# Reordering of the pair-product matmul turns into a second-chunk pass followed by a first-chunk pass, with the buffer-reuse waits moved to match

A Trainium2 kernel in raw Bass, reviewed for correctness before it was run.

## The reference

~~~python
import numpy as np
import jax
import jax.numpy as jnp
def _softmax(x, axis=-1):
    return jax.nn.softmax(x, axis=axis)
def _gelu(x):
    return jax.nn.gelu(x, approximate=True)
def _silu(x):
    return jax.nn.silu(x)
def _sigmoid(x):
    return jax.nn.sigmoid(x)
def _layernorm(x, axis=-1, eps=1e-05):
    m = jnp.mean(x, axis=axis, keepdims=True)
    v = jnp.var(x, axis=axis, keepdims=True)
    return (x - m) / jnp.sqrt(v + eps)
def _scatter_add(tgt, idx, src, axis=0):
    return tgt.at[idx].add(src)
def _segment_sum(src, seg, n):
    return jax.ops.segment_sum(src, seg, n)
kernel_name = 'mk_dlrm_tower_d1_rec_r8_7ae8a9'
def setup_inputs(seed: int=0):
    np.random.seed(seed)
    _w = jnp.asarray
    def _rec_inputs():
        import jax
        import jax.numpy as jnp
        _tk = jax.random.key(seed)
        dense_ctx = jax.random.normal(jax.random.fold_in(_tk, 190), (512, 16), jnp.float32)
        ids = jnp.stack([jax.random.randint(jax.random.fold_in(_tk, 200 + f), (512,), 0, v, jnp.int32) for f, v in enumerate([1250, 1000, 1000, 12500, 12500, 125000, 12500, 125000, 1250, 1000, 1000, 1000, 125000, 125000, 12500, 1250, 1000, 125000, 1000, 1000, 1000, 125000, 12500, 125000, 12500, 12500])], axis=1)
        tbl_0 = 0.05 * jax.random.normal(jax.random.fold_in(_tk, 500 + 0), (1250, 32), jnp.float32)
        tbl_1 = 0.05 * jax.random.normal(jax.random.fold_in(_tk, 500 + 1), (1000, 32), jnp.float32)
        tbl_2 = 0.05 * jax.random.normal(jax.random.fold_in(_tk, 500 + 2), (1000, 32), jnp.float32)
        tbl_3 = 0.05 * jax.random.normal(jax.random.fold_in(_tk, 500 + 3), (12500, 32), jnp.float32)
        tbl_4 = 0.05 * jax.random.normal(jax.random.fold_in(_tk, 500 + 4), (12500, 32), jnp.float32)
        tbl_5 = 0.05 * jax.random.normal(jax.random.fold_in(_tk, 500 + 5), (125000, 32), jnp.float32)
        tbl_6 = 0.05 * jax.random.normal(jax.random.fold_in(_tk, 500 + 6), (12500, 32), jnp.float32)
        tbl_7 = 0.05 * jax.random.normal(jax.random.fold_in(_tk, 500 + 7), (125000, 32), jnp.float32)
        tbl_8 = 0.05 * jax.random.normal(jax.random.fold_in(_tk, 500 + 8), (1250, 32), jnp.float32)
        tbl_9 = 0.05 * jax.random.normal(jax.random.fold_in(_tk, 500 + 9), (1000, 32), jnp.float32)
        tbl_10 = 0.05 * jax.random.normal(jax.random.fold_in(_tk, 500 + 10), (1000, 32), jnp.float32)
        tbl_11 = 0.05 * jax.random.normal(jax.random.fold_in(_tk, 500 + 11), (1000, 32), jnp.float32)
        tbl_12 = 0.05 * jax.random.normal(jax.random.fold_in(_tk, 500 + 12), (125000, 32), jnp.float32)
        tbl_13 = 0.05 * jax.random.normal(jax.random.fold_in(_tk, 500 + 13), (125000, 32), jnp.float32)
        tbl_14 = 0.05 * jax.random.normal(jax.random.fold_in(_tk, 500 + 14), (12500, 32), jnp.float32)
        tbl_15 = 0.05 * jax.random.normal(jax.random.fold_in(_tk, 500 + 15), (1250, 32), jnp.float32)
        tbl_16 = 0.05 * jax.random.normal(jax.random.fold_in(_tk, 500 + 16), (1000, 32), jnp.float32)
        tbl_17 = 0.05 * jax.random.normal(jax.random.fold_in(_tk, 500 + 17), (125000, 32), jnp.float32)
        tbl_18 = 0.05 * jax.random.normal(jax.random.fold_in(_tk, 500 + 18), (1000, 32), jnp.float32)
        tbl_19 = 0.05 * jax.random.normal(jax.random.fold_in(_tk, 500 + 19), (1000, 32), jnp.float32)
        tbl_20 = 0.05 * jax.random.normal(jax.random.fold_in(_tk, 500 + 20), (1000, 32), jnp.float32)
        tbl_21 = 0.05 * jax.random.normal(jax.random.fold_in(_tk, 500 + 21), (125000, 32), jnp.float32)
        tbl_22 = 0.05 * jax.random.normal(jax.random.fold_in(_tk, 500 + 22), (12500, 32), jnp.float32)
        tbl_23 = 0.05 * jax.random.normal(jax.random.fold_in(_tk, 500 + 23), (125000, 32), jnp.float32)
        tbl_24 = 0.05 * jax.random.normal(jax.random.fold_in(_tk, 500 + 24), (12500, 32), jnp.float32)
        tbl_25 = 0.05 * jax.random.normal(jax.random.fold_in(_tk, 500 + 25), (12500, 32), jnp.float32)
        _rk = jax.random.fold_in(_tk, 7)
        W_top1 = 0.0606339 * jax.random.normal(jax.random.fold_in(_tk, 801), (272, 512), jnp.float32)
        W_top2 = 0.0441942 * jax.random.normal(jax.random.fold_in(_tk, 802), (512, 256), jnp.float32)
        W_top3 = 0.0625 * jax.random.normal(jax.random.fold_in(_tk, 803), (256, 1), jnp.float32)
        b_top1 = jnp.zeros((512,), jnp.float32)
        b_top2 = jnp.zeros((256,), jnp.float32)
        return (dense_ctx, ids, tbl_0, tbl_1, tbl_2, tbl_3, tbl_4, tbl_5, tbl_6, tbl_7, tbl_8, tbl_9, tbl_10, tbl_11, tbl_12, tbl_13, tbl_14, tbl_15, tbl_16, tbl_17, tbl_18, tbl_19, tbl_20, tbl_21, tbl_22, tbl_23, tbl_24, tbl_25, W_top1, b_top1, W_top2, b_top2, W_top3)
    dense_ctx, ids, tbl_0, tbl_1, tbl_2, tbl_3, tbl_4, tbl_5, tbl_6, tbl_7, tbl_8, tbl_9, tbl_10, tbl_11, tbl_12, tbl_13, tbl_14, tbl_15, tbl_16, tbl_17, tbl_18, tbl_19, tbl_20, tbl_21, tbl_22, tbl_23, tbl_24, tbl_25, W_top1, b_top1, W_top2, b_top2, W_top3 = _rec_inputs()
    def _L0_rec_setup():
        import jax, jax.numpy as jnp
        import numpy as np
        M_FIELDS = 26
        H1 = 128
        H2 = 128
        BATCH = 256
        EMB_K = 32
        def _cin_layer(x_prev, x0, W, b):
            return jnp.einsum('bik,bjk,hij->bhk', x_prev, x0, W) + b[None, :, None]
        key = jax.random.key(seed)
        k0, k1, k2, k3, k4 = jax.random.split(key, 5)
        inputs = jax.random.normal(k0, (BATCH, M_FIELDS, EMB_K), dtype=jnp.float32)
        W1 = jax.random.normal(k1, (H1, M_FIELDS, M_FIELDS), dtype=jnp.float32) * 0.05
        b1 = jax.random.normal(k2, (H1,), dtype=jnp.float32) * 0.05
        W2 = jax.random.normal(k3, (H2, H1, M_FIELDS), dtype=jnp.float32) * 0.05
        b2 = jax.random.normal(k4, (H2,), dtype=jnp.float32) * 0.05
        return {'inputs': inputs, 'W1': W1, 'b1': b1, 'W2': W2, 'b2': b2}
    _L0_rec_all = _L0_rec_setup()
    _L0_rec_in = {k: v for k, v in _L0_rec_all.items() if k in ('W1', 'b1', 'W2', 'b2')}
    del _L0_rec_all
    return {'dense_ctx': dense_ctx, 'ids': ids, 'tbl_0': tbl_0, 'tbl_1': tbl_1, 'tbl_2': tbl_2, 'tbl_3': tbl_3, 'tbl_4': tbl_4, 'tbl_5': tbl_5, 'tbl_6': tbl_6, 'tbl_7': tbl_7, 'tbl_8': tbl_8, 'tbl_9': tbl_9, 'tbl_10': tbl_10, 'tbl_11': tbl_11, 'tbl_12': tbl_12, 'tbl_13': tbl_13, 'tbl_14': tbl_14, 'tbl_15': tbl_15, 'tbl_16': tbl_16, 'tbl_17': tbl_17, 'tbl_18': tbl_18, 'tbl_19': tbl_19, 'tbl_20': tbl_20, 'tbl_21': tbl_21, 'tbl_22': tbl_22, 'tbl_23': tbl_23, 'tbl_24': tbl_24, 'tbl_25': tbl_25, 'W_top1': W_top1, 'b_top1': b_top1, 'W_top2': W_top2, 'b_top2': b_top2, 'W_top3': W_top3, 'L0_rec_W1': _L0_rec_in['W1'], 'L0_rec_b1': _L0_rec_in['b1'], 'L0_rec_W2': _L0_rec_in['W2'], 'L0_rec_b2': _L0_rec_in['b2']}
def reference(dense_ctx, ids, tbl_0, tbl_1, tbl_2, tbl_3, tbl_4, tbl_5, tbl_6, tbl_7, tbl_8, tbl_9, tbl_10, tbl_11, tbl_12, tbl_13, tbl_14, tbl_15, tbl_16, tbl_17, tbl_18, tbl_19, tbl_20, tbl_21, tbl_22, tbl_23, tbl_24, tbl_25, W_top1, b_top1, W_top2, b_top2, W_top3, L0_rec_W1, L0_rec_b1, L0_rec_W2, L0_rec_b2):
    import jax
    import jax.numpy as jnp
    def _L0_rec_ref(inputs, W1, b1, W2, b2):
        import jax, jax.numpy as jnp
        import numpy as np
        M_FIELDS = 26
        H1 = 128
        H2 = 128
        BATCH = 256
        EMB_K = 32
        def _cin_layer(x_prev, x0, W, b):
            return jnp.einsum('bik,bjk,hij->bhk', x_prev, x0, W) + b[None, :, None]
        x1 = _cin_layer(inputs, inputs, W1, b1)
        x2 = _cin_layer(x1, inputs, W2, b2)
        res = jnp.concatenate([x1, x2], axis=1)
        return jnp.sum(res, axis=-1)
    e = jnp.stack([tbl_0[ids[:, 0]], tbl_1[ids[:, 1]], tbl_2[ids[:, 2]], tbl_3[ids[:, 3]], tbl_4[ids[:, 4]], tbl_5[ids[:, 5]], tbl_6[ids[:, 6]], tbl_7[ids[:, 7]], tbl_8[ids[:, 8]], tbl_9[ids[:, 9]], tbl_10[ids[:, 10]], tbl_11[ids[:, 11]], tbl_12[ids[:, 12]], tbl_13[ids[:, 13]], tbl_14[ids[:, 14]], tbl_15[ids[:, 15]], tbl_16[ids[:, 16]], tbl_17[ids[:, 17]], tbl_18[ids[:, 18]], tbl_19[ids[:, 19]], tbl_20[ids[:, 20]], tbl_21[ids[:, 21]], tbl_22[ids[:, 22]], tbl_23[ids[:, 23]], tbl_24[ids[:, 24]], tbl_25[ids[:, 25]]], axis=1)
    z = _L0_rec_ref(e, L0_rec_W1, L0_rec_b1, L0_rec_W2, L0_rec_b2)
    z = z.reshape(z.shape[0], -1)
    h = jnp.concatenate([z, dense_ctx], axis=1)
    h = jnp.maximum(h @ W_top1 + b_top1, 0.0)
    h = jnp.maximum(h @ W_top2 + b_top2, 0.0)
    y = h @ W_top3
    return y
_drawn_inputs = setup_inputs
def setup_inputs(seed=0):
    import zlib
    import numpy as np
    out = dict(_drawn_inputs(seed))
    spreads = {'b_top1': (0.0, 2.0), 'b_top2': (0.0, 0.8)}
    factors = {'tbl_0': 8.0,
     'tbl_1': 8.0,
     'tbl_2': 8.0,
     'tbl_3': 8.0,
     'tbl_4': 8.0,
     'tbl_5': 8.0,
     'tbl_6': 8.0,
     'tbl_7': 8.0,
     'tbl_8': 8.0,
     'tbl_9': 8.0,
     'tbl_10': 8.0,
     'tbl_11': 8.0,
     'tbl_12': 8.0,
     'tbl_13': 8.0,
     'tbl_14': 8.0,
     'tbl_15': 8.0,
     'tbl_16': 8.0,
     'tbl_17': 8.0,
     'tbl_18': 8.0,
     'tbl_19': 8.0,
     'tbl_20': 8.0,
     'tbl_21': 7.701,
     'tbl_22': 8.0,
     'tbl_23': 8.0,
     'tbl_24': 8.0,
     'tbl_25': 8.0,
     'L0_rec_W1': 8.0,
     'L0_rec_W2': 4.119,
     'dense_ctx': 5.77}
    for name, (base, spread) in spreads.items():
        noise = np.random.default_rng([zlib.crc32(name.encode()), seed]).standard_normal(out[name].shape)
        drawn = base * np.exp(spread * noise) if base else spread * noise
        out[name] = jnp.asarray(drawn.astype(out[name].dtype))
    for name, factor in factors.items():
        out[name] = (out[name] * factor).astype(out[name].dtype)
    return out
~~~

## The kernel before

This version passed the check below.

~~~python
import concourse.bass as bass
from concourse import mybir
from contextlib import ExitStack
P = 128
BATCH, FIELDS, EMB, HID = 512, 26, 32, 128
DENSE, TOP1, TOP2 = 16, 512, 256
TILES = BATCH // P
QUADS = P // EMB
STEPS = P // QUADS
def tri(m):
    return m * (m + 1) // 2
A, CUT = 14, 9
NB = FIELDS - A
AA0, BB0 = 1, 1 + tri(CUT)
ROWS0 = BB0 + tri(NB)
MID = tri(A) - tri(CUT)
ROWS1 = MID + A
PAIRS = ROWS0 + ROWS1
HALF = 64
SINGLES0, SINGLES1 = FIELDS + 1, FIELDS - CUT + 1
COLS = FIELDS + 2
SHORT = 5
LONG = SINGLES0 - SHORT
NEW = 6
SLOTS = SINGLES0 + NEW
UPPER = SHORT + NEW
Z1_ONE, Z1_MIX = 0, SLOTS
WSLOTS = SLOTS + 2
MIX = [(A, A + 8), (A + 8, FIELDS)]
MIX_ROWS = [8 * A, (NB - 8) * A + MID]
BBS = A * FIELDS
ONES = BBS + NB * NB
FW = ONES + 1
GROUPS = [(0, 9), (9, 14), (21, 26), (16, 21), (14, 16)]
NG = len(GROUPS)
TURN = 4
TURNS = STEPS // TURN
def bb_row(z):
    return BB0 + tri(FIELDS - 1 - z)
def slot(f):
    return f + 1
def mid_cols(c0, c1):
    out = []
    if c0 < 15:
        out.append((c0, min(c1, 15), c0 + SLOTS - 15, 0))
    if c1 > 15:
        out.append((max(c0, 15), c1, max(c0, 15) + 7, HALF))
    return out
def program(nc, ids, tables, dense, W1, b1, W2, b2, Wt1, bt1, Wt2, bt2, Wt3, y):
    f32, i32 = mybir.dt.float32, mybir.dt.int32
    ALU, ACT = mybir.AluOpType, mybir.ActivationFunctionType
    ctx = ExitStack()
    with ctx:
        def sb(name, shape, dt=f32):
            return ctx.enter_context(nc.sbuf_tensor(name, shape, dt))
        def ps(name):
            return ctx.enter_context(nc.psum_tensor(name, [P, 512], f32))
        def sem(name):
            return ctx.enter_context(nc.semaphore(name))
        idx = sb("idx", [P, TILES, FIELDS], i32)
        rows = sb("rows", [P, TILES, FIELDS * EMB])
        eT = sb("eT", [P, STEPS, FIELDS])
        DIAG = STEPS * COLS * QUADS
        region1 = sb("region1", [P, max(FIELDS * FW, STEPS * PAIRS + DIAG)])
        F = region1[:, 0:FIELDS * FW].rearrange("p (j n) -> p j n", n=FW)
        pairs = [sb("pairs", [P, STEPS, PAIRS])[:, :, :],
                 region1[:, 0:STEPS * PAIRS].rearrange("p (s r) -> p s r", r=PAIRS)]
        e_diag = [sb("e_diag", [P, STEPS, COLS, QUADS])[:, :, :, :],
                  region1[:, STEPS * PAIRS:STEPS * PAIRS + DIAG].rearrange(
                      "p (s j q) -> p s j q", j=COLS, q=QUADS)]
        region2 = sb("region2", [P, WSLOTS * P])
        w2 = region2[:, 0:HID * FIELDS].rearrange("p (i j) -> p i j", j=FIELDS)
        WT = region2[:, :].rearrange("p (s h) -> p s h", h=P)
        wsym = sb("wsym", [P, WSLOTS, P])
        region3 = sb("region3", [P, SLOTS * P])
        w2T = region3[:, 0:FIELDS * P].rearrange("p (j h) -> p j h", h=P)
        T = region3[:, :].rearrange("p (s n) -> p s n", n=P)
        L = sb("L", [P, NB + 1, P])
        gmix = sb("gmix", [P, 2, P])
        w1 = sb("w1", [P, FIELDS, FIELDS])
        S = sb("S", [P, FW])
        ident = sb("ident", [P, P])
        wt1 = sb("wt1", [P, 2, TOP1])
        wt1d = sb("wt1d", [P, TOP1])
        wt2 = sb("wt2", [P, TOP1 // P, TOP2])
        wt3 = sb("wt3", [P, TOP2 // P])
        bias = sb("bias", [P, 8])
        bias_k = sb("bias_k", [P, 2])
        dense_rows = sb("dense_rows", [P, TILES, DENSE])
        denseT = sb("denseT", [P, TILES, STEPS, QUADS])
        z = sb("z", [P, 2, P])
        h1 = sb("h1", [P, TOP1 // P, P])
        h2 = sb("h2", [P, TOP2 // P, P])
        yrow = sb("yrow", [1, TILES, QUADS, STEPS])
        p_t = [[ps("p_t00"), ps("p_t01")], [ps("p_t10"), ps("p_t11")]]
        p_z2, p_h1, p_x, p_w = ps("p_z2"), ps("p_h1"), ps("p_x"), ps("p_w")
        p_w2 = [p_t[0][0], p_t[0][1], p_w, p_x]
        p_f = [p_t[1][0], p_t[1][1], p_z2, p_h1]
        p_wt = [p_w, p_x]
        ids_in, w1_in, w2_in, b1_in, small_in, dense_in, top_in = map(
            sem, ("ids_in", "w1_in", "w2_in", "b1_in", "small_in", "dense_in", "top_in"))
        field_in = [[sem(f"field_in{t}_{g}") for g in range(NG)] for t in range(TILES)]
        ident_zero, ident_ready = sem("ident_zero"), sem("ident_ready")
        diag_zero = [sem("diag_zero0"), sem("diag_zero1")]
        static_ready = [sem("static_ready0"), sem("static_ready1")]
        pad_ready, wsym_zero = sem("pad_ready"), sem("wsym_zero")
        dense_t, dense_saved = sem("dense_t"), sem("dense_saved")
        w2t_done, w2t_saved = sem("w2t_done"), sem("w2t_saved")
        s_sum, s_ready = sem("s_sum"), sem("s_ready")
        f_done, f_saved = sem("f_done"), sem("f_saved")
        wsym_part, wsym_base, wsym_z1, wsym_ready = map(
            sem, ("wsym_part", "wsym_base", "wsym_z1", "wsym_ready"))
        wt_done = sem("wt_done")
        wt_saved = [sem("wt_saved_act"), sem("wt_saved_dve")]
        et_ready, pairs_ready, diag_ready = map(sem, ("et_ready", "pairs_ready", "diag_ready"))
        t_done = [sem("t0_done"), sem("t1_done")]
        t_saved = [sem("t0_saved"), sem("t1_saved")]
        mix_in = [sem(f"mix_in{t}") for t in range(TILES)]
        z1_done, z2_done, z_saved = map(sem, ("z1_done", "z2_done", "z_saved"))
        h1_done, h1_saved, h2_done, h2_saved, y_done, y_saved = map(
            sem, ("h1_done", "h1_saved", "h2_done", "h2_saved", "y_done", "y_saved"))
        h1_saved_dve, h2_saved_dve = sem("h1_saved_dve"), sem("h2_saved_dve")
        bias_ready, out_done = sem("bias_ready"), sem("out_done")
        W2T = [(max(c - 4, 0), c) for c in range(FIELDS, 0, -4)]
        WT_BANKS = -(-WSLOTS // 4)
        SMALL = 4
        LAST = TILES - 1
        def f_count(j):
            return FIELDS - j
        def h1_sum(c):
            bank = (p_h1, p_w)[c // 2]
            return bank[:, c % 2 * P:(c % 2 + 1) * P]
        def h2_sum(c):
            return p_x[:, P:2 * P] if c == 0 else p_z2[:, P:2 * P]
        def mix_move(queue, t, c):
            if c == FIELDS:
                dst, src = gmix[MIX_ROWS[1] - MID:MIX_ROWS[1], 1, :], L[0:MID, NB, :]
            else:
                part = 0 if c < MIX[0][1] else 1
                r = (c - MIX[part][0]) * A
                dst, src = gmix[r:r + A, part, :], L[MID:ROWS1, c - A, :]
            queue.dma_start(dst, src).then_inc(mix_in[t], 16)
        MIX_SP = 7
        block = ctx.enter_context(nc.Block())
        @block.sync
        def _(sp):
            sp.dma_start(idx[:, :, :], ids.rearrange("(t p) f -> p t f", p=P)).then_inc(ids_in, 16)
            sp.dma_start(region2[:, 0:HID * FIELDS], W2.rearrange("h i j -> h (i j)")).then_inc(w2_in, 16)
            sp.dma_start(wt1[:, :, :], Wt1[0:2 * P, :].rearrange("(c p) n -> p c n", p=P)).then_inc(top_in, 16)
            sp.wait_ge(pad_ready, 2)
            sp.dma_start(wt1d[0:DENSE, :], Wt1[2 * P:2 * P + DENSE, :]).then_inc(top_in, 16)
            sp.dma_start(wt2[:, :, :], Wt2.rearrange("(c p) n -> p c n", p=P)).then_inc(top_in, 16)
            sp.dma_start(wt3[:, :], Wt3.rearrange("(c p) o -> p (c o)", p=P),
                         allow_slow_non_contiguous=True).then_inc(top_in, 16)
            for t in range(TILES):
                sp.wait_ge(t_saved[1], TURNS * (t + 1))
                for c in range(A, A + MIX_SP):
                    mix_move(sp, t, c)
            sp.wait_ge(y_saved, TILES)
            sp.dma_start(y.rearrange("b o -> o b"), yrow[:, :, :, :].rearrange("o t q s -> o (t q s)")
                         ).then_inc(out_done, 16)
            sp.wait_ge(out_done, 16)
        @block.gpsimd
        def _(pool):
            nc.gpsimd.memset(ident[:, :], 0.0).then_inc(ident_zero, 1)
            pool.wait_ge(ident_zero, 1)
            nc.gpsimd.affine_select(out=ident[:, :], in_=ident[:, :], compare_op=ALU.not_equal, fill=1.0,
                                    base=0, pattern=[[-1, P]], channel_multiplier=1).then_inc(ident_ready, 1)
            pool.wait_ge(ids_in, 16)
            for t in range(TILES):
                for g, (f0, f1) in enumerate(GROUPS):
                    for f in range(f0, f1):
                        pool.indirect_dma_start(
                            rows[:, t, f * EMB:(f + 1) * EMB], None, tables[f],
                            bass.IndirectOffsetOnAxis(ap=idx[:, t, f:f + 1], axis=0),
                        ).then_inc(field_in[t][g], 16)
        @block.scalar
        def _(act):
            act.dma_start(S[:, ONES:FW], b1.unsqueeze(1), allow_slow_non_contiguous=True).then_inc(b1_in, 16)
            act.dma_start(w1[:, :, :], W1).then_inc(w1_in, 16)
            act.dma_start(bias[:, 0:1], b1.unsqueeze(1), allow_slow_non_contiguous=True).then_inc(small_in, 16)
            act.dma_start(bias[:, 1:2], b2.unsqueeze(1), allow_slow_non_contiguous=True).then_inc(small_in, 16)
            act.dma_start(bias[:, 2:6], bt1.rearrange("(c p) -> p c", p=P),
                          allow_slow_non_contiguous=True).then_inc(small_in, 16)
            act.dma_start(bias[:, 6:8], bt2.rearrange("(c p) -> p c", p=P),
                          allow_slow_non_contiguous=True).then_inc(small_in, 16)
            act.dma_start(dense_rows[:, :, :], dense.rearrange("(t p) d -> p t d", p=P)).then_inc(dense_in, 16)
            def spread(t, g):
                f0, f1 = GROUPS[g]
                act.wait_ge(et_ready, NG * t + g + 1)
                if g == 0:
                    if t < 2:
                        act.wait_ge(static_ready[t], 1)
                    else:
                        act.wait_ge(t_done[1], TURNS * (t - 1))
                if f0 < A:
                    nc.scalar.copy(pairs[t % 2][:, :, ROWS0 + MID + f0:ROWS0 + MID + f1], eT[:, :, f0:f1])
                for q in range(QUADS):
                    part = slice(q * EMB, (q + 1) * EMB)
                    last = nc.scalar.copy(e_diag[t % 2][part, :, slot(f0):slot(f1), q], eT[part, :, f0:f1])
                last.then_inc(diag_ready, 1)
            def save_first(t, k):
                n, bank = TURNS * t + k, p_t[0][k % 2]
                cols = slice(k * TURN * QUADS, (k + 1) * TURN * QUADS)
                act.wait_ge(t_done[0], n + 1)
                sums = bank[:, 0:TURN * SINGLES0 * QUADS].rearrange("p (b s q) -> p s b q", b=TURN, q=QUADS)
                nc.scalar.copy(T[0:ROWS0, 0:LONG, cols].rearrange("p s (b q) -> p s b q", q=QUADS),
                               sums[0:ROWS0, 0:LONG, :, :])
                nc.scalar.copy(T[0:HALF, LONG:SINGLES0, cols].rearrange("p s (b q) -> p s b q", q=QUADS),
                               sums[0:HALF, LONG:SINGLES0, :, :]).then_inc(t_saved[0], 1)
            def save_z(t):
                act.wait_ge(bias_ready, 1)
                if t:
                    act.wait_ge(h1_done, 2 * t)
                act.wait_ge(z2_done, t + 1)
                nc.scalar.activation(z[:, 1, :], p_z2[:, 0:P], ACT.Identity, bias=bias_k[:, 1:2]).then_inc(z_saved, 1)
                act.wait_ge(z1_done, t + 1)
                nc.scalar.activation(z[:, 0, :], p_x[:, 0:P], ACT.Identity, bias=bias_k[:, 0:1]).then_inc(z_saved, 1)
            def save_h1(t):
                if t:
                    act.wait_ge(h2_done, t)
                act.wait_ge(h1_done, 2 * t + 1)
                for c in range(TOP1 // P // (2 if t == LAST else 1)):
                    if c == 2:
                        act.wait_ge(h1_done, 2 * t + 2)
                    nc.scalar.activation(h1[:, c, :], h1_sum(c), ACT.Relu, bias=bias[:, 2 + c:3 + c]
                                         ).then_inc(h1_saved, 1)
            def save_h2(t):
                act.wait_ge(h2_done, t + 1)
                if t:
                    act.wait_ge(y_done, t)
                for c in range(TOP2 // P // (2 if t == LAST else 1)):
                    last = nc.scalar.activation(h2[:, c, :], h2_sum(c), ACT.Relu, bias=bias[:, 6 + c:7 + c])
                last.then_inc(h2_saved, 1)
            def save_y(t):
                act.wait_ge(y_done, t + 1)
                nc.scalar.copy(yrow[0:1, t, :, :],
                               p_x[0:1, 3 * P:4 * P].rearrange("o (s q) -> o q s", q=QUADS)).then_inc(y_saved, 1)
            def move_mix(t):
                act.wait_ge(t_saved[1], TURNS * (t + 1))
                for c in range(A + MIX_SP, FIELDS + 1):
                    mix_move(act, t, c)
            for i, (j0, j1) in enumerate(W2T):
                n = j1 - j0
                act.wait_ge(w2t_done, i + 1)
                nc.scalar.copy(w2T[:, j0:j1, :],
                               p_w2[i % 4][:, 0:n * P].rearrange("p (j h) -> p j h", h=P)).then_inc(w2t_saved, 1)
            def base_weights(j):
                if j < A:
                    if j < CUT:
                        dst = wsym[:, slot(j), AA0 + tri(j):AA0 + tri(j) + j + 1]
                    else:
                        (_, _, s, half), = mid_cols(j, j + 1)
                        r = half + tri(j) - tri(CUT)
                        dst = wsym[:, s, r:r + j + 1]
                    nc.scalar.copy(dst, F[:, j, FIELDS * j:FIELDS * j + j + 1])
                else:
                    nc.scalar.copy(wsym[:, slot(0):slot(A), bb_row(j)], F[:, j, j:BBS:FIELDS])
                    nc.scalar.copy(wsym[:, slot(A):slot(j + 1), bb_row(j)],
                                   F[:, j, BBS + j - A:BBS + (j - A) * (NB + 1) + 1:NB])
            act.wait_ge(wsym_zero, 1)
            for j in reversed(range(FIELDS)):
                act.wait_ge(f_done, f_count(j))
                nc.scalar.copy(F[:, j, :], p_f[f_count(j + 1) % 4][:, 0:FW]).then_inc(f_saved, 1)
                if j < FIELDS - 1:
                    act.wait_ge(f_saved, f_count(j + 1))
                    base_weights(j + 1)
                if j == 20:
                    spread(0, 0)
                if j == 13:
                    spread(0, 1)
                if j == 6:
                    spread(0, 2)
            act.wait_ge(f_saved, FIELDS)
            base_weights(0)
            nc.scalar.copy(wsym[:, slot(0):slot(FIELDS), 0], F[:, :, ONES]).then_inc(wsym_base, 1)
            spread(0, 3)
            spread(0, 4)
            def pair_weights(s, r, col, n):
                return nc.scalar.copy(wsym[:, s, r:r + n], S[:, col:col + n])
            z1_copies = (
                [(Z1_ONE, AA0 + tri(b), FIELDS * b, b + 1) for b in range(CUT)]
                + [(Z1_ONE, bb_row(f), BBS + (f - A) * (NB + 1), FIELDS - f) for f in range(A, FIELDS)]
                + [(Z1_MIX + 1, MIX_ROWS[1] - MID + tri(b) - tri(CUT), FIELDS * b, b + 1) for b in range(CUT, A)])
            def save_second(t, k, engine_copy):
                bank = p_t[1][k % 2]
                cols = slice(k * TURN * QUADS, (k + 1) * TURN * QUADS)
                sums = bank[:, 0:TURN * SINGLES1 * QUADS].rearrange("p (b s q) -> p s b q", b=TURN, q=QUADS)
                engine_copy(L[0:ROWS1, :, cols].rearrange("p s (b q) -> p s b q", q=QUADS),
                            sums[0:ROWS1, A - CUT:SINGLES1, :, :])
                engine_copy(T[0:HALF, SINGLES0:SLOTS, cols].rearrange("p s (b q) -> p s b q", q=QUADS),
                            sums[0:HALF, 0:NEW, :, :])
                return engine_copy(T[HALF:P, LONG:SLOTS, cols].rearrange("p s (b q) -> p s b q", q=QUADS),
                                   sums[0:HALF, NEW:NEW + UPPER, :, :])
            for k in range(TURNS):
                save_first(0, k)
                act.wait_ge(t_done[1], k + 1)
                save_second(0, k, nc.scalar.copy).then_inc(t_saved[1], 1)
                for args in z1_copies[4 * k:4 * k + 4]:
                    pair_weights(*args)
            for part in (0, 1):
                c0, c1 = MIX[part]
                last = nc.scalar.copy(
                    wsym[:, Z1_MIX + part, 0:(c1 - c0) * A].rearrange("p (c a) -> p c a", a=A),
                    S[:, 0:BBS].rearrange("p (a c) -> p c a", c=FIELDS)[:, c0:c1, :])
            last.then_inc(wsym_z1, 1)
            move_mix(0)
            for i in range(0, WT_BANKS, 2):
                n = min(4, WSLOTS - 4 * i)
                act.wait_ge(wt_done, i + 1)
                nc.scalar.copy(WT[0:ROWS0, 4 * i:4 * i + n, :],
                               p_wt[0][0:ROWS0, 0:n * P].rearrange("p (s h) -> p s h", h=P)).then_inc(wt_saved[0], 1)
            act.wait_ge(dense_t, 1)
            nc.scalar.copy(denseT[0:DENSE, :, :, :],
                           p_h1[0:DENSE, :].rearrange("d (t q s) -> d t s q", t=TILES, q=QUADS)).then_inc(dense_saved, 1)
            for t in range(1, TILES):
                spread(t, 0)
                spread(t, 1)
                save_z(t - 1)
                spread(t, 2)
                save_h1(t - 1)
                save_h2(t - 1)
                save_y(t - 1)
                spread(t, 3)
                spread(t, 4)
                for k in range(TURNS):
                    save_first(t, k)
                move_mix(t)
            save_z(LAST)
            save_h1(LAST)
            save_h2(LAST)
            save_y(LAST)
        @block.vector
        def _(dve):
            nc.vector.memset(denseT[:, :, :, :], 0.0).then_inc(pad_ready, 1)
            nc.vector.memset(wt1d[:, :], 0.0).then_inc(pad_ready, 1)
            nc.vector.memset(wsym[:, :, :], 0.0).then_inc(wsym_zero, 1)
            def statics(n):
                nc.vector.memset(e_diag[n][:, :, :, :], 0.0).then_inc(diag_zero[n], 1)
                nc.vector.memset(pairs[n][:, :, 0:1], 1.0)
                dve.wait_ge(diag_zero[n], 1)
                for q in range(QUADS):
                    last = nc.vector.memset(e_diag[n][q * EMB:(q + 1) * EMB, :, 0:COLS:COLS - 1, q], 1.0)
                last.then_inc(static_ready[n], 1)
            statics(0)
            dve.wait_ge(w1_in, 16)
            nc.vector.tensor_tensor(
                S[:, 0:BBS].rearrange("p (a c) -> p a c", c=FIELDS), w1[:, 0:A, :],
                w1[:, :, 0:A].rearrange("p c a -> p a c"), ALU.add)
            nc.vector.tensor_tensor(
                S[:, BBS:ONES].rearrange("p (m l) -> p m l", l=NB), w1[:, A:FIELDS, A:FIELDS],
                w1[:, A:FIELDS, A:FIELDS].rearrange("p l m -> p m l"), ALU.add).then_inc(s_sum, 1)
            dve.wait_ge(s_sum, 1)
            w1f = w1[:, :, :].rearrange("p l m -> p (l m)")
            nc.vector.tensor_copy(S[:, 0:BBS:FIELDS + 1], w1f[:, 0:BBS:FIELDS + 1])
            nc.vector.tensor_copy(S[:, BBS:ONES:NB + 1],
                                  w1f[:, A * (FIELDS + 1)::FIELDS + 1]).then_inc(s_ready, 1)
            dve.wait_ge(small_in, 16 * SMALL)
            nc.vector.tensor_scalar(bias_k[:, :], bias[:, 0:2], float(EMB), None, ALU.mult).then_inc(bias_ready, 1)
            def group(t, g):
                f0, f1 = GROUPS[g]
                dve.wait_ge(field_in[t][g], 16 * (f1 - f0))
                if t and g == 0:
                    dve.wait_ge(diag_ready, NG * t)
                nc.vector.transpose(eT[:, :, f0:f1].rearrange("p b f -> p f b"),
                                    rows[:, t, f0 * EMB:f1 * EMB].rearrange("p (f k) -> p f k", k=EMB)
                                    ).then_inc(et_ready, 1)
                dve.wait_ge(et_ready, NG * t + g + 1)
                if t >= 2 and g == 0:
                    dve.wait_ge(t_done[1], TURNS * (t - 1))
                for m in range(f0, f1) if f0 < A else reversed(range(f0, f1)):
                    if m < A:
                        r, a0, a1 = (AA0 + tri(m) if m < CUT else ROWS0 + tri(m) - tri(CUT)), 0, m + 1
                    else:
                        r, a0, a1 = bb_row(m), m, FIELDS
                    last = nc.vector.tensor_tensor(
                        pairs[t % 2][:, :, r:r + a1 - a0], eT[:, :, a0:a1],
                        eT[:, :, m:m + 1].to_broadcast([P, STEPS, a1 - a0]), ALU.mult)
                last.then_inc(pairs_ready, 1)
            def low_rows(b, c0, c1):
                if b < CUT:
                    r = AA0 + tri(b)
                    return [(c0, c1, wsym[:, slot(c0):slot(c1), r:r + b + 1])]
                r = tri(b) - tri(CUT)
                return [(a, e, wsym[:, s:s + e - a, half + r:half + r + b + 1]) for a, e, s, half in mid_cols(c0, c1)]
            def sum_two_high(m):
                ys = slice(bb_row(m) + 1, bb_row(m) + FIELDS - m)
                nc.vector.tensor_tensor(
                    wsym[:, slot(0):slot(A), ys],
                    F[:, m, 0:BBS].rearrange("p (c y) -> p c y", y=FIELDS)[:, :, m + 1:FIELDS],
                    F[:, m + 1:FIELDS, m:BBS:FIELDS].rearrange("p y c -> p c y"), ALU.add)
                n = m - A + 1
                return nc.vector.tensor_tensor(
                    wsym[:, slot(A):slot(m + 1), ys],
                    F[:, m, BBS:BBS + n * NB].rearrange("p (c y) -> p c y", y=NB)[:, :, m + 1 - A:NB],
                    F[:, m + 1:FIELDS, BBS + m - A:BBS + m - A + (n - 1) * NB + 1:NB].rearrange("p y c -> p c y"), ALU.add)
            def add_third_high(m, low):
                ys = slice(bb_row(m), bb_row(m) + FIELDS - m)
                c0, c1 = (0, A) if low else (A, m)
                dst = wsym[:, slot(c0):slot(c1), ys]
                col = BBS + (m - A) * (NB + 1)
                return nc.vector.tensor_tensor(dst, dst, F[:, c0:c1, col:col + FIELDS - m], ALU.add)
            def sum_two_low(b):
                for c0, c1, dst in low_rows(b, b + 1, FIELDS):
                    last = nc.vector.tensor_tensor(
                        dst, F[:, c0:c1, FIELDS * b:FIELDS * b + b + 1],
                        F[:, b, 0:(b + 1) * FIELDS].rearrange("p (a c) -> p c a", c=FIELDS)[:, c0:c1, :], ALU.add)
                return last
            def add_third_low(b):
                for c0, c1, dst in low_rows(b, b, FIELDS):
                    dst = dst[:, :, 0:b]
                    last = nc.vector.tensor_tensor(
                        dst, dst, F[:, 0:b, FIELDS * b + c0:FIELDS * b + c1].rearrange("p a c -> p c a"), ALU.add)
                return last
            def two_high(m0, m1):
                for m in reversed(range(m0, m1)):
                    dve.wait_ge(f_saved, f_count(m))
                    sum_two_high(m)
            def two_low(b0, b1):
                for b in reversed(range(b0, b1)):
                    dve.wait_ge(f_saved, f_count(b))
                    last = sum_two_low(b)
                return last
            dve.wait_ge(wsym_zero, 1)
            group(0, 0)
            two_high(19, FIELDS - 1)
            group(0, 1)
            two_high(A, 19)
            group(0, 2)
            two_low(8, A)
            group(0, 3)
            two_low(3, 8)
            group(0, 4)
            two_low(0, 3).then_inc(wsym_part, 1)
            dve.wait_ge(wsym_part, 1)
            dve.wait_ge(wsym_base, 1)
            for m in range(A, FIELDS):
                add_third_high(m, True)
                if m > A:
                    add_third_high(m, False)
            for b in range(1, A):
                last = add_third_low(b)
            last.then_inc(wsym_ready, 1)
            dve.wait_ge(wsym_ready, 1)
            statics(1)
            for i in range(1, WT_BANKS, 2):
                n = min(4, WSLOTS - 4 * i)
                dve.wait_ge(wt_done, i + 1)
                nc.vector.tensor_copy(WT[0:ROWS0, 4 * i:4 * i + n, :],
                                      p_wt[1][0:ROWS0, 0:n * P].rearrange("p (s h) -> p s h", h=P)
                                      ).then_inc(wt_saved[1], 1)
            def save_second(t, k):
                bank = p_t[1][k % 2]
                cols = slice(k * TURN * QUADS, (k + 1) * TURN * QUADS)
                dve.wait_ge(t_done[1], TURNS * t + k + 1)
                sums = bank[:, 0:TURN * SINGLES1 * QUADS].rearrange("p (b s q) -> p s b q", b=TURN, q=QUADS)
                nc.vector.tensor_copy(L[0:ROWS1, :, cols].rearrange("p s (b q) -> p s b q", q=QUADS),
                                      sums[0:ROWS1, A - CUT:SINGLES1, :, :])
                nc.vector.tensor_copy(T[0:HALF, SINGLES0:SLOTS, cols].rearrange("p s (b q) -> p s b q", q=QUADS),
                                      sums[0:HALF, 0:NEW, :, :])
                nc.vector.tensor_copy(T[HALF:P, LONG:SLOTS, cols].rearrange("p s (b q) -> p s b q", q=QUADS),
                                      sums[0:HALF, NEW:NEW + UPPER, :, :]).then_inc(t_saved[1], 1)
            for t in range(1, TILES):
                for g in range(NG):
                    group(t, g)
                for k in range(TURNS):
                    save_second(t, k)
            dve.wait_ge(h2_done, LAST)
            dve.wait_ge(h1_done, 2 * TILES)
            for c in (2, 3):
                nc.vector.tensor_scalar(h1[:, c, :], h1_sum(c), bias[:, 2 + c:3 + c], 0.0, ALU.add, ALU.max
                                        ).then_inc(h1_saved_dve, 1)
            dve.wait_ge(h2_done, TILES)
            dve.wait_ge(y_done, LAST)
            nc.vector.tensor_scalar(h2[:, 1, :], h2_sum(1), bias[:, 7:8], 0.0, ALU.add, ALU.max).then_inc(h2_saved_dve, 1)
        @block.tensor
        def _(pe):
            pe.wait_ge(ident_ready, 1)
            pe.wait_ge(w2_in, 16)
            for i, (j0, j1) in enumerate(W2T):
                if i >= 4:
                    pe.wait_ge(w2t_saved, i - 3)
                for j in range(j0, j1):
                    last = nc.tensor.transpose(p_w2[i % 4][:, (j - j0) * P:(j - j0 + 1) * P], w2[:, :, j], ident[:, :])
                last.then_inc(w2t_done, 1)
            pe.wait_ge(s_ready, 1)
            pe.wait_ge(b1_in, 16)
            for i, (j0, j1) in enumerate(W2T):
                pe.wait_ge(w2t_saved, i + 1)
                for j in reversed(range(j0, j1)):
                    n = f_count(j + 1)
                    if n >= 4:
                        pe.wait_ge(f_saved, n - 3)
                    nc.tensor.matmul(p_f[n % 4][:, 0:FW], w2T[:, j, :], S[:, :], start=True, stop=True).then_inc(f_done, 1)
            def turn(t, k):
                n = TURNS * t + k
                if n >= 2:
                    pe.wait_ge(t_saved[0], n - 1)
                for b in range(TURN):
                    s, w = k * TURN + b, SINGLES0 * QUADS
                    last = nc.tensor.matmul(
                        p_t[0][k % 2][0:ROWS0, b * w:(b + 1) * w], pairs[t % 2][:, s, 0:ROWS0],
                        e_diag[t % 2][:, s, 0:SINGLES0, :].rearrange("p j q -> p (j q)"), start=True, stop=True)
                last.then_inc(t_done[0], 1)
                if n >= 2:
                    pe.wait_ge(t_saved[1], n - 1)
                for b in range(TURN):
                    s, w = k * TURN + b, SINGLES1 * QUADS
                    last = nc.tensor.matmul(
                        p_t[1][k % 2][0:ROWS1, b * w:(b + 1) * w], pairs[t % 2][:, s, ROWS0:PAIRS],
                        e_diag[t % 2][:, s, slot(CUT):COLS, :].rearrange("p j q -> p (j q)"), start=True, stop=True)
                last.then_inc(t_done[1], 1)
            def turns(t):
                pe.wait_ge(pairs_ready, NG * (t + 1))
                pe.wait_ge(diag_ready, NG * (t + 1))
                for k in range(TURNS):
                    turn(t, k)
            def weighted(out, terms):
                for n, (w, x) in enumerate(terms):
                    last = nc.tensor.matmul(out, w, x, start=(n == 0), stop=(n == len(terms) - 1))
                return last
            def dense_part(t):
                if t:
                    pe.wait_ge(h1_saved, 4 * t)
                for c in range(TOP1 // P):
                    nc.tensor.matmul(h1_sum(c), wt1d[:, c * P:(c + 1) * P],
                                     denseT[:, t, :, :].rearrange("d s q -> d (s q)"),
                                     start=(c % 2 == 0), stop=False, skip_group_check=True)
            def z_sums(t):
                for chunk in (0, 1):
                    pe.wait_ge(t_saved[chunk], TURNS * (t + 1))
                if t:
                    pe.wait_ge(y_saved, t)
                    pe.wait_ge(z_saved, 2 * t)
                weighted(p_z2[:, 0:P], [(WT[0:ROWS0, s, :], T[0:ROWS0, s, :]) for s in range(SLOTS) if s != Z1_ONE]
                         ).then_inc(z2_done, 1)
                pe.wait_ge(mix_in[t], 16 * (NB + 1))
                weighted(p_x[:, 0:P], [(WT[0:ROWS0, Z1_ONE, :], T[0:ROWS0, Z1_ONE, :])]
                         + [(WT[0:MIX_ROWS[m], Z1_MIX + m, :], gmix[0:MIX_ROWS[m], m, :]) for m in (0, 1)]
                         ).then_inc(z1_done, 1)
            def h1_sums(t):
                for n, half in enumerate((1, 0)):
                    pe.wait_ge(z_saved, 2 * t + n + 1)
                    for c in range(TOP1 // P):
                        last = nc.tensor.matmul(h1_sum(c), wt1[:, half, c * P:(c + 1) * P], z[:, half, :],
                                                start=False, stop=(n == 1), skip_group_check=True)
                        if n == 1 and c % 2 == 1:
                            last.then_inc(h1_done, 1)
            def h2_sums(t):
                for k in range(TOP1 // P):
                    if t == LAST and k >= 2:
                        pe.wait_ge(h1_saved_dve, k - 1)
                    else:
                        pe.wait_ge(h1_saved, 4 * t + k + 1)
                    for c in range(TOP2 // P):
                        last = nc.tensor.matmul(h2_sum(c), wt2[:, k, c * P:(c + 1) * P], h1[:, k, :],
                                                start=(k == 0), stop=(k == TOP1 // P - 1))
                last.then_inc(h2_done, 1)
            def y_sums(t):
                for k in range(TOP2 // P):
                    if t == LAST and k:
                        pe.wait_ge(h2_saved_dve, 1)
                    else:
                        pe.wait_ge(h2_saved, t + 1)
                    last = nc.tensor.matmul(p_x[0:1, 3 * P:4 * P], wt3[:, k:k + 1], h2[:, k, :],
                                            start=(k == 0), stop=(k == TOP2 // P - 1))
                last.then_inc(y_done, 1)
            pe.wait_ge(f_saved, FIELDS)
            turns(0)
            pe.wait_ge(wsym_ready, 1)
            pe.wait_ge(wsym_z1, 1)
            for i in range(WT_BANKS):
                if i >= 2:
                    pe.wait_ge(wt_saved[i % 2], i // 2)
                for s in range(4 * i, min(4 * i + 4, WSLOTS)):
                    last = nc.tensor.transpose(p_wt[i % 2][0:ROWS0, (s % 4) * P:(s % 4 + 1) * P],
                                               wsym[:, s, 0:ROWS0], ident[:, :])
                last.then_inc(wt_done, 1)
            pe.wait_ge(dense_in, 16)
            for t in range(TILES):
                last = nc.tensor.matmul(p_h1[0:DENSE, t * P:(t + 1) * P], dense_rows[:, t, :], ident[:, :],
                                        start=True, stop=True)
            last.then_inc(dense_t, 1)
            pe.wait_ge(wt_saved[0], -(-WT_BANKS // 2))
            pe.wait_ge(wt_saved[1], WT_BANKS // 2)
            pe.wait_ge(top_in, 16 * 4)
            pe.wait_ge(pad_ready, 2)
            pe.wait_ge(dense_saved, 1)
            for t in range(TILES):
                dense_part(t)
                z_sums(t)
                if t < LAST:
                    pe.wait_ge(pairs_ready, NG * (t + 1) + 3)
                h1_sums(t)
                h2_sums(t)
                y_sums(t)
                if t < LAST:
                    turns(t + 1)
def kernel(**inputs):
    import numpy as np
    import concourse.bacc as bacc
    from concourse.bass_utils import run_bass_kernel_spmd
    nc = bacc.Bacc("TRN2", target_bir_lowering=False, num_devices=1)
    arrays = {}
    def dram(name):
        a = np.ascontiguousarray(inputs[name])
        arrays[f"in_{name}"] = a
        return nc.dram_tensor(f"in_{name}", a.shape, mybir.dt.from_np(a.dtype), kind="ExternalInput").ap()
    y = nc.dram_tensor("out_y", (BATCH, 1), mybir.dt.float32, kind="ExternalOutput").ap()
    program(nc, dram("ids"), [dram(f"tbl_{f}") for f in range(FIELDS)], dram("dense_ctx"),
            dram("L0_rec_W1"), dram("L0_rec_b1"), dram("L0_rec_W2"), dram("L0_rec_b2"),
            dram("W_top1"), dram("b_top1"), dram("W_top2"), dram("b_top2"), dram("W_top3"), y)
    result = run_bass_kernel_spmd(nc, [arrays], core_ids=[0])
    return result.results[0]["out_y"]
~~~

## The change

The second chunk of pair products needs only the pair rows of field groups 0 and 1, so TensorE can start on it while VectorE is still forming the rows of group 4. The combined turn is split into `turn_second` and `turn_first`. `turns(t)` runs all eight second-chunk turns after `pairs_ready >= NG * t + 2`, then all eight first-chunk turns after the full count. Since the first chunk is now the last reader of `pairs` and `e_diag`, the waits that release those buffers move from `t_done[1]` to `t_done[0]`.

~~~diff
--- before.py
+++ after.py
@@ -191,9 +191,9 @@
                 if g == 0:
                     if t < 2:
                         act.wait_ge(static_ready[t], 1)
                     else:
-                        act.wait_ge(t_done[1], TURNS * (t - 1))
+                        act.wait_ge(t_done[0], TURNS * (t - 1))
                 if f0 < A:
                     nc.scalar.copy(pairs[t % 2][:, :, ROWS0 + MID + f0:ROWS0 + MID + f1], eT[:, :, f0:f1])
                 for q in range(QUADS):
                     part = slice(q * EMB, (q + 1) * EMB)
@@ -366,9 +366,9 @@
                                     rows[:, t, f0 * EMB:f1 * EMB].rearrange("p (f k) -> p f k", k=EMB)
                                     ).then_inc(et_ready, 1)
                 dve.wait_ge(et_ready, NG * t + g + 1)
                 if t >= 2 and g == 0:
-                    dve.wait_ge(t_done[1], TURNS * (t - 1))
+                    dve.wait_ge(t_done[0], TURNS * (t - 1))
                 for m in range(f0, f1) if f0 < A else reversed(range(f0, f1)):
                     if m < A:
                         r, a0, a1 = (AA0 + tri(m) if m < CUT else ROWS0 + tri(m) - tri(CUT)), 0, m + 1
                     else:
@@ -491,9 +491,9 @@
                     n = f_count(j + 1)
                     if n >= 4:
                         pe.wait_ge(f_saved, n - 3)
                     nc.tensor.matmul(p_f[n % 4][:, 0:FW], w2T[:, j, :], S[:, :], start=True, stop=True).then_inc(f_done, 1)
-            def turn(t, k):
+            def turn_first(t, k):
                 n = TURNS * t + k
                 if n >= 2:
                     pe.wait_ge(t_saved[0], n - 1)
                 for b in range(TURN):
@@ -501,8 +501,10 @@
                     last = nc.tensor.matmul(
                         p_t[0][k % 2][0:ROWS0, b * w:(b + 1) * w], pairs[t % 2][:, s, 0:ROWS0],
                         e_diag[t % 2][:, s, 0:SINGLES0, :].rearrange("p j q -> p (j q)"), start=True, stop=True)
                 last.then_inc(t_done[0], 1)
+            def turn_second(t, k):
+                n = TURNS * t + k
                 if n >= 2:
                     pe.wait_ge(t_saved[1], n - 1)
                 for b in range(TURN):
                     s, w = k * TURN + b, SINGLES1 * QUADS
@@ -510,12 +512,15 @@
                         p_t[1][k % 2][0:ROWS1, b * w:(b + 1) * w], pairs[t % 2][:, s, ROWS0:PAIRS],
                         e_diag[t % 2][:, s, slot(CUT):COLS, :].rearrange("p j q -> p (j q)"), start=True, stop=True)
                 last.then_inc(t_done[1], 1)
             def turns(t):
-                pe.wait_ge(pairs_ready, NG * (t + 1))
+                pe.wait_ge(pairs_ready, NG * t + 2)
                 pe.wait_ge(diag_ready, NG * (t + 1))
                 for k in range(TURNS):
-                    turn(t, k)
+                    turn_second(t, k)
+                pe.wait_ge(pairs_ready, NG * (t + 1))
+                for k in range(TURNS):
+                    turn_first(t, k)
             def weighted(out, terms):
                 for n, (w, x) in enumerate(terms):
                     last = nc.tensor.matmul(out, w, x, start=(n == 0), stop=(n == len(terms) - 1))
                 return last
~~~

## The check

The check is the build for the chip, then a run in the instruction-level simulator with its race detector on. The run must end, and the outputs must be finite and agree with the reference within bounds. The ways it can end:

A. it passes
B. a data race: two accesses to the same memory (SBUF, PSUM or DRAM) that nothing orders, a PSUM bank conflict among them
C. a semaphore race: a wait that different increments can meet, or an increment or clear that is not ordered with a wait and can change what the wait sees
D. deadlock or hang: instructions wait on each other for ever, whether the build finds the cycle, the simulator stops, or the run times out
E. NaN or inf turns up in an output or on the way
F. wrong values: finite, but they differ from the reference by more than the check allows
G. a read of memory that was never written or still holds another tile's data, or an access out of bounds
H. the build refuses the kernel: no space, an operand or instruction that the hardware rules do not allow, or a check of the builder such as low-precision accumulation
I. the chip stops the program with an error

## The review, before the run

Constants: QUADS = 4, STEPS = 32, TURN = 4, TURNS = 8, NG = 5, MID = 60, ROWS0 = 124, ROWS1 = 74, PAIRS = 198. Each chunk has two PSUM banks, `p_t[c][0]` and `p_t[c][1]`.

**Order of turns against the engines that empty the banks (highest risk).** `turn_second(t, k)` waits for `t_saved[1] >= n - 1` once n >= 2, so TensorE can run only two second-chunk turns ahead of evacuation. For tiles 1 to 3 the evacuators are separate. VectorE runs `save_second(t, k)`, and ScalarE runs `save_first(t, k)`. A pass of eight second turns then drains through VectorE alone.

Tile 0 is different. VectorE's loop is `for t in range(1, TILES)`, so ScalarE does both evacuations, and the change leaves its loop as it was:

`save_first(0, k)` / `act.wait_ge(t_done[1], k + 1)` / `save_second(0, k, nc.scalar.copy).then_inc(t_saved[1], 1)`

Traced from the start of `turns(0)`:
- TensorE runs `turn_second(0, 0)` and `turn_second(0, 1)`. Now `t_done[1]` = 2 and `t_done[0]` = 0.
- TensorE reaches `turn_second(0, 2)` with n = 2 and waits for `t_saved[1] >= 1`.
- ScalarE is in `save_first(0, 0)` at `act.wait_ge(t_done[0], n + 1)`, which asks for `t_done[0] >= 1`.
- `t_done[0]` is incremented only in `turn_first`, which TensorE issues after all eight second turns.
- `t_saved[1]` for tile 0 is incremented only by ScalarE's `save_second(0, 0)`, which follows `save_first(0, 0)` in its queue.

Each engine waits on the other, and no other increment of either semaphore is reachable. VectorE then stops at `dve.wait_ge(wt_done, 2)`, since the weight transposes come after `turns(0)`. SP stops at `t_saved[1] >= 8`. In the old order each turn issued both chunks, so `t_done[0]` reached 1 before TensorE needed `t_saved[1]`.

**Whether something fails earlier.** The new early start is `pairs_ready >= 2`.
- Rows ROWS0 to 183 are the products for m = 9..13, written by group 1.
- Rows 184 to 197 are ScalarE's copies for f < 14, covered by `diag_ready >= 5`.
- Groups 2 to 4 write `bb_row(m)` rows, which end at row 123. The second-chunk read of 124 to 197 is therefore disjoint from VectorE writes still in flight.
- The second chunk reads `e_diag` slots 10 to 27. All five spreads are covered by `diag_ready`, and the constant slots by `static_ready`, on which the first spread waited.
- Column 0 of `pairs` belongs to the first chunk, which still waits for the full `pairs_ready`.

**PSUM reuse.** `p_t[1]` earlier served `p_f`, and `p_t[0]` served `p_w2`. `pe.wait_ge(f_saved, FIELDS)` still stands before `turns(0)`, and ScalarE's `w2T` copies precede its F copies. This is safe.

**Release of `pairs` and `e_diag`.** The changed `t_done[0] >= TURNS * (t - 1)` for t >= 2 is correct: the first-chunk turns come last, and matmuls complete in order, as the Trainium skill's TensorE page says. T and L of the previous tile stay protected, because `z_sums(t)` precedes `turns(t + 1)` on TensorE and waits for `mix_in[t]`.

**Semaphore clarity.** `pairs_ready` has one producer, VectorE, in program order. The partial count of 2 can only mean groups 0 and 1.

**Shapes and numerics.** The matmul operands, output slices and start/stop flags are unchanged. Build rules are not touched.

The place that deserves the least trust is ScalarE's tile-0 loop, which still alternates first and second while TensorE now issues all seconds before any first. A matching repair would evacuate all second turns of tile 0 before the first ones, keeping the `z1_copies` between them.

Chances: A 1%, B 2%, C 1%, D 94%, E 0.5%, F 0.5%, G 0.5%, H 0.5%, I 0%.

Forecast: D.

## The result

The version deadlocked.

~~~text
DeadlockException: Deadlock detected!
simulate(): machine quiescent with 56 timeline(s) still parked — deadlock:
  core 0 I-1112: parked on SemWait { wait: SyncWait { sync_type: semaphore, id: 147, ant_name: Some("wt_done"), wait_mode: sem_ge_imm, wait_value: Some(2), wait_reg: None }, receive_overhead_ns: 7 }
  core 0 I-1114: parked on DeviceAcquire { device: Engine { engine: DVE, component: WAIT_STAGE }, role: OTHER, parts: DeviceParts { mask: 65535, mode: 0 } }
  core 0 I-1116: parked on DeviceAcquire { device: Engine { engine: DVE, component: WAIT_STAGE }, role: OTHER, parts: DeviceParts { mask: 65535, mode: 0 } }
  core 0 I-1118: parked on DeviceAcquire { device: Engine { engine: DVE, component: WAIT_STAGE }, role: OTHER, parts: DeviceParts { mask: 65535, mode: 0 } }
  core 0 I-1120: parked on DeviceAcquire { device: Engine { engine: DVE, component: WAIT_STAGE }, role: OTHER, parts: DeviceParts { mask: 65535, mode: 0 } }
  core 0 I-1452: parked on DeviceAcquire { device: Engine { engine: PE, component: WAIT_STAGE }, role: OTHER, parts: DeviceParts { mask: 65535, mode: 0 } }
  core 0 I-1452: parked on SemWait { wait: SyncWait { sync_type: semaphore, id: 156, ant_name: Some("t1_saved"), wait_mode: sem_ge_imm, wait_value: Some(1), wait_reg: None }, receive_overhead_ns: 29 }
  core 0 I-1453: parked on DeviceAcquire { device: Engine { engine: PE, component: WAIT_STAGE }, role: OTHER, parts: DeviceParts { mask: 65535, mode: 0 } }
  core 0 I-1454: parked on DeviceAcquire { device: Engine { engine: PE, component: WAIT_STAGE }, role: OTHER, parts: DeviceParts { mask: 65535, mode: 0 } }
  core 0 I-1455: parked on DeviceAcquire { device: Engine { engine: PE, component: WAIT_STAGE }, role: OTHER, parts: DeviceParts { mask: 65535, mode: 0 } }
  core 0 I-1457: parked on DeviceAcquire { device: Engine { engine: PE, component: WAIT_STAGE }, role: OTHER, parts: DeviceParts { mask: 65535, mode: 0 } }
  core 0 I-1458: parked on DeviceAcquire { device: Engine { engine: PE, component: WAIT_STAGE }, role: OTHER, parts: DeviceParts { mask: 65535, mode: 0 } }
  core 0 I-1459: parked on DeviceAcquire { device: Engine { engine: PE, component: WAIT_STAGE }, role: OTHER, parts: DeviceParts { mask: 65535, mode: 0 } }
  core 0 I-1460: parked on DeviceAcquire { device: Engine { engine: PE, component: WAIT_STAGE }, role: OTHER, parts: DeviceParts { mask: 65535, mode: 0 } }
  core 0 I-1462: parked on DeviceAcquire { device: Engine { engine: PE, component: ISSUE_QUEUE }, role: OTHER, parts: DeviceParts { mask: 65535, mode: 0 } }
[cut]
~~~

## The repair

A later version passed the same check. Against the failing version:

~~~diff
--- before.py
+++ after.py
@@ -293,9 +293,10 @@
                 return engine_copy(T[HALF:P, LONG:SLOTS, cols].rearrange("p s (b q) -> p s b q", q=QUADS),
                                    sums[0:HALF, NEW:NEW + UPPER, :, :])
             for k in range(TURNS):
-                save_first(0, k)
                 act.wait_ge(t_done[1], k + 1)
                 save_second(0, k, nc.scalar.copy).then_inc(t_saved[1], 1)
+            for k in range(TURNS):
+                save_first(0, k)
                 for args in z1_copies[4 * k:4 * k + 4]:
                     pair_weights(*args)
             for part in (0, 1):
~~~

## Why

The fault lies in the new order inside `turns`, set against a ScalarE loop for tile 0 that kept the old order. TensorE's `turns(t)` now issues `turn_second(t, k)` for all eight k, and only then `turn_first(t, k)`. ScalarE's loop still begins each trip with `save_first(0, k)`, and then runs `act.wait_ge(t_done[1], k + 1)` and `save_second(0, k, nc.scalar.copy).then_inc(t_saved[1], 1)`.

Code order on the two engines for tile 0 is as follows.
- TensorE: `turn_second(0, 0)`, `turn_second(0, 1)`, `turn_second(0, 2)`, and so on up to k = 7. `turn_first(0, 0)`, whose last matmul is the first to increment `t_done[0]`, comes after them.
- ScalarE: `save_first(0, 0)`, which waits at `act.wait_ge(t_done[0], n + 1)`. `save_second(0, 0)`, the first to increment `t_saved[1]`, comes after it.

Two second turns go through because the wait is guarded by `if n >= 2:`. At k = 2, n is 2, so TensorE runs `pe.wait_ge(t_saved[1], n - 1)` and asks for 1. ScalarE asks for `t_done[0]` at 1. TensorE waits for an increment that lies behind ScalarE's wait, and ScalarE waits for an increment that lies behind TensorE's wait.

The tool message agrees. Semaphore `t1_saved` is `t_saved[1]`. I-1452 on PE is parked on it with `wait_value: Some(1)`. Of TensorE's waits on that semaphore, only the one with n = 2 asks for 1, so this is `turn_second(0, 2)`. The later PE entries are parked behind it at the wait stage and issue queue. I-1112 on DVE waits for `wt_done` at 2, which is `dve.wait_ge(wt_done, i + 1)` with i = 1. Those transposes follow `turns(0)` on TensorE, so this wait is a consequence.

ScalarE's own entry is not in the printed part of the list, but its position follows from the code. TensorE has passed `pe.wait_ge(diag_ready, NG * (t + 1))`, which needs the copies of `spread(0, 4)`. The next thing on ScalarE that can block is `save_first(0, 0)`.

The repair splits ScalarE's loop. The first loop runs all eight `save_second(0, k, ...)`, each after `act.wait_ge(t_done[1], k + 1)`, and the second runs `save_first(0, k)`. ScalarE now asks for `t_done[1]` at 1, which `turn_second(0, 0)` supplies, and evacuation follows TensorE's order. This cures the cycle: no wait was removed or weakened, and the repaired version passed.

Several lines have no part in the deadlock:
- The `z1_copies` lines only end up in the second loop. They touch `wsym` and `S` and contain no wait.
- The early start `pairs_ready >= NG * t + 2` is already met at the hang, because VectorE has passed all five groups of tile 0 to reach its `wt_done` wait.
- The two waits moved to `t_done[0]` run only for t >= 2 and are not reached. The repaired version keeps them.

For tiles 1 to 3 VectorE runs `save_second` and ScalarE runs `save_first` in separate queues, so this cycle cannot form there, and the repair leaves that code alone. Whether the reordering saves time is not settled by anything shown.

## On a chip

Yes, it would hang on a chip too (not run): each of the two engines waits for an increment that stands behind the other's wait, and VectorE's own increments of `t_saved[1]`, for tiles 1 to 3, stand behind its `wt_done` wait, whatever the timing. The Trainium skill's page on debugging hangs names an unsatisfiable set of semaphore waits as a cause of kernel hangs, and such an execute ends when the runtime's timeout expires; the cycle itself rests on the code.

## The review in hindsight

The review was right, and its tile-0 trace decided it. It saw that VectorE's loop is `for t in range(1, TILES)`, so one engine empties both chunks of tile 0 in a fixed order, and it then counted TensorE's allowance of two turns down to `turn_second(0, 2)` with `t_saved[1] >= 1`. The tool parks PE on exactly that value.

It also foretold VectorE's stop at `wt_done` 2, which the tool shows. Its statement that SP stops at `t_saved[1] >= 8` follows from the code but is not in the printed part of the list.

The repair it proposed, all second evacuations before the first ones, is the one that passed. The only difference is that the `z1_copies` stand with the first evacuations instead of between the two groups, which does not bear on the cycle. No real flaw is found.

## What to carry to other kernels

When a producer's issue order over several buffers is changed, list every engine that drains those buffers and compare its order with the new one, including special trips such as a first tile handled by a different engine. With two banks per stream the producer can run only two turns ahead, so a consumer that serves two streams in one queue must take them in an order that this depth allows. Count to the first turn whose reuse wait is active and check that the increment it needs does not stand behind a wait for something the producer issues later.
